# Reordering of the gated-FFN tail: tile order on the tensor and scalar engines, PSUM bank assignment for quantised-x transposes and gate outputs, and the mean used for centring

A Trainium2 kernel in raw Bass, reviewed for correctness before it was run.

## The reference

~~~python
import numpy as np
import jax
import jax.numpy as jnp
def _softmax(x, axis=-1):
    return jax.nn.softmax(x, axis=axis)
def _gelu(x):
    return jax.nn.gelu(x, approximate=True)
def _silu(x):
    return jax.nn.silu(x)
def _sigmoid(x):
    return jax.nn.sigmoid(x)
def _layernorm(x, axis=-1, eps=1e-05):
    m = jnp.mean(x, axis=axis, keepdims=True)
    v = jnp.var(x, axis=axis, keepdims=True)
    return (x - m) / jnp.sqrt(v + eps)
def _scatter_add(tgt, idx, src, axis=0):
    return tgt.at[idx].add(src)
def _segment_sum(src, seg, n):
    return jax.ops.segment_sum(src, seg, n)
kernel_name = 'mk_flamingo_gated_d1_seqx_r8_bae4a1'
def setup_inputs(seed: int=0):
    np.random.seed(seed)
    _w = jnp.asarray
    def _rec_inputs():
        import jax
        import jax.numpy as jnp
        _rk = jax.random.key(seed)
        x = 0.0003765 + 1 * jax.random.normal(jax.random.fold_in(_rk, 1), (8, 128, 256), jnp.float32)
        _lenS = 128 - jax.random.randint(jax.random.fold_in(_rk, 7), (8,), 0, max(1, 128 // 4) + 1, jnp.int32)
        _lenS2 = 128 - jax.random.randint(jax.random.fold_in(_rk, 8), (8,), 0, max(1, 128 // 4) + 1, jnp.int32)
        _ctx_2048P = jax.random.normal(jax.random.fold_in(_rk, 11), (8, 16, 256), jnp.float32)
        _ctx_2048c = jax.random.dirichlet(jax.random.fold_in(_rk, 511), 0.3 * jnp.ones((16,), jnp.float32), (8, 128))
        _ctx_2048t = jnp.einsum('bsk,bkd->bsd', _ctx_2048c, _ctx_2048P)
        _ctx_2048t = _ctx_2048t * jax.lax.rsqrt(jnp.mean(jnp.square(_ctx_2048t)) + 1e-12) * 0.953939
        ctx_2048 = -0.000292821 + 1.00034 * (_ctx_2048t + 0.3 * jax.random.normal(jax.random.fold_in(_rk, 611), (8, 128, 256), jnp.float32))
        _g = jax.random.normal(jax.random.fold_in(_rk, 9001), (2, 1), jnp.float32)
        _g = jnp.sign(_g) * jnp.maximum(jnp.abs(_g), 1.0) + (_g == 0) * 1.0
        g_xattn = _g[0]
        g_ffn = _g[1]
        return (x, ctx_2048, g_xattn, g_ffn)
    x, ctx_2048, g_xattn, g_ffn = _rec_inputs()
    def _L0_xattn_setup():
        import jax, jax.numpy as jnp
        import numpy as np
        key = jax.random.key(seed)
        k1, k2, k3, k4, k5 = jax.random.split(key, 5)
        B, D_MODEL, L = (2, 128, 256)
        HEAD_DIM = 8
        H = D_MODEL // HEAD_DIM
        return {'k': jax.random.normal(k1, (B, D_MODEL, L), dtype=jnp.float32), 'v': jax.random.normal(k2, (B, D_MODEL, L), dtype=jnp.float32), 'q': jax.random.normal(k3, (B, D_MODEL, L), dtype=jnp.float32), 'ssm_kernel': jax.random.normal(k4, (H, L), dtype=jnp.float32), 'D': jax.random.normal(k5, (H,), dtype=jnp.float32), 'head_dim': HEAD_DIM}
    _L0_xattn_all = _L0_xattn_setup()
    _L0_xattn_in = {k: v for k, v in _L0_xattn_all.items() if k in ('ssm_kernel', 'D')}
    del _L0_xattn_all
    def _L0_ffn_setup():
        import jax, jax.numpy as jnp
        import numpy as np
        EPS = 1e-05
        def _quant_weight(w):
            scale = jnp.mean(jnp.abs(w)) + EPS
            wq = jnp.clip(jnp.round(w / scale), -1.0, 1.0) * scale
            return w + jax.lax.stop_gradient(wq - w)
        def _quant_act(x):
            scale = jnp.maximum(jnp.max(jnp.abs(x), axis=-1, keepdims=True), EPS) / 127.0
            xq = jnp.clip(jnp.round(x / scale), -128.0, 127.0) * scale
            return x + jax.lax.stop_gradient(xq - x)
        def bitlinear(x, w):
            return jnp.einsum('bsi,oi->bso', _quant_act(x), _quant_weight(w))
        key = jax.random.key(seed)
        k1, k2, k3, k4 = jax.random.split(key, 4)
        d_model, d_ff = (256, 1024)
        B, S = (4, 256)
        x = jax.random.normal(k1, (B, S, d_model), dtype=jnp.float32)
        w_gate = jax.random.normal(k2, (d_ff, d_model), dtype=jnp.float32) * 0.02
        w_up = jax.random.normal(k3, (d_ff, d_model), dtype=jnp.float32) * 0.02
        w_down = jax.random.normal(k4, (d_model, d_ff), dtype=jnp.float32) * 0.02
        return {'x': x, 'w_gate': w_gate, 'w_up': w_up, 'w_down': w_down}
    _L0_ffn_all = _L0_ffn_setup()
    _L0_ffn_in = {k: v for k, v in _L0_ffn_all.items() if k in ('w_gate', 'w_up', 'w_down')}
    del _L0_ffn_all
    return {'x': x, 'ctx_2048': ctx_2048, 'g_xattn': g_xattn, 'g_ffn': g_ffn, 'L0_xattn_ssm_kernel': _L0_xattn_in['ssm_kernel'], 'L0_xattn_D': _L0_xattn_in['D'], 'L0_ffn_w_gate': _L0_ffn_in['w_gate'], 'L0_ffn_w_up': _L0_ffn_in['w_up'], 'L0_ffn_w_down': _L0_ffn_in['w_down']}
def reference(x, ctx_2048, g_xattn, g_ffn, L0_xattn_ssm_kernel, L0_xattn_D, L0_ffn_w_gate, L0_ffn_w_up, L0_ffn_w_down):
    import jax
    import jax.numpy as jnp
    def _L0_xattn_ref(k, v, q, ssm_kernel, D, head_dim):
        import jax, jax.numpy as jnp
        import numpy as np
        B, HD, L = k.shape
        H = HD // head_dim
        fft_size = 2 * L
        k_ = k.reshape(B, H, head_dim, L)
        v_ = v.reshape(B, H, head_dim, L)
        q_ = q.reshape(B, H, head_dim, L)
        kv = jnp.einsum('bhil,bhjl->bijhl', k_, v_)
        kv_f = jnp.fft.rfft(kv, n=fft_size)
        kernel_f = jnp.fft.rfft(ssm_kernel, n=fft_size)
        y = jnp.fft.irfft(kv_f * kernel_f, n=fft_size)[..., :L]
        out = y + kv * D[None, None, None, :, None]
        out = jnp.einsum('bijhl,bhil->bjhl', out, q_)
        out = jnp.transpose(out, (0, 2, 1, 3)).reshape(B, H * head_dim, L)
        return out.astype(k.dtype)
    def _L0_ffn_ref(x, w_gate, w_up, w_down):
        import jax, jax.numpy as jnp
        import numpy as np
        EPS = 1e-05
        def _quant_weight(w):
            scale = jnp.mean(jnp.abs(w)) + EPS
            wq = jnp.clip(jnp.round(w / scale), -1.0, 1.0) * scale
            return w + jax.lax.stop_gradient(wq - w)
        def _quant_act(x):
            scale = jnp.maximum(jnp.max(jnp.abs(x), axis=-1, keepdims=True), EPS) / 127.0
            xq = jnp.clip(jnp.round(x / scale), -128.0, 127.0) * scale
            return x + jax.lax.stop_gradient(xq - x)
        def bitlinear(x, w):
            return jnp.einsum('bsi,oi->bso', _quant_act(x), _quant_weight(w))
        gate = jax.nn.sigmoid(bitlinear(x, w_gate))
        up = bitlinear(x, w_up)
        h = gate * up
        return bitlinear(h, w_down)
    x = x + jnp.tanh(g_xattn[0]) * _L0_xattn_ref(ctx_2048, ctx_2048, _layernorm(x, axis=-1), L0_xattn_ssm_kernel, L0_xattn_D, 8)
    x = x + jnp.tanh(g_ffn[0]) * _L0_ffn_ref(_layernorm(x, axis=-1), L0_ffn_w_gate, L0_ffn_w_up, L0_ffn_w_down)
    return x
_drawn_inputs = setup_inputs
def setup_inputs(seed=0):
    import zlib
    import numpy as np
    out = dict(_drawn_inputs(seed))
    spreads = {}
    factors = {'L0_ffn_w_gate': 8.0, 'L0_ffn_w_up': 8.0, 'L0_ffn_w_down': 8.0}
    for name, (base, spread) in spreads.items():
        noise = np.random.default_rng([zlib.crc32(name.encode()), seed]).standard_normal(out[name].shape)
        drawn = base * np.exp(spread * noise) if base else spread * noise
        out[name] = jnp.asarray(drawn.astype(out[name].dtype))
    for name, factor in factors.items():
        out[name] = (out[name] * factor).astype(out[name].dtype)
    return out
~~~

## The kernel before

This version passed the check below.

~~~python
from contextlib import ExitStack
import concourse.bass as bass
from concourse import mybir
ALU = mybir.AluOpType
ACT = mybir.ActivationFunctionType
F32 = mybir.dt.float32
BF16 = mybir.dt.bfloat16
AX_X = mybir.AxisListType.X
LN_EPS = 1e-5
Q_EPS = 1e-5
ROUND = 12582912.0
P = 128
HD = 8
HB = HD // 2
PAIRS = 3 * HB * HB
GH = 4
def gated_block(nc, x, ctx_in, g_xattn, g_ffn, filt, D, w_gate, w_up, w_down, out):
    B, S, L = x.shape
    H = filt.shape[0]
    F = w_gate.shape[0]
    NH = 2
    BH = B // NH
    NP = B // 2
    LB = L // P
    KT = L // P
    FT = F // P
    NG = H // GH
    ROWS = LB * BH
    SLOTS = HD
    ACC = SLOTS // 4
    FW = 512
    NF = F // FW
    assert S == P and L == 2 * P and B == 8 and H * HD == P and F == 2 * FW
    with ExitStack() as ctx:
        def sb(name, shape, dt=F32):
            return ctx.enter_context(nc.sbuf_tensor(name, shape, dt))
        def ps(name, shape):
            return ctx.enter_context(nc.psum_tensor(name, shape, F32))
        def sem(name):
            return ctx.enter_context(nc.semaphore(name))
        x_sb = sb("x_sb", [P, B, L])
        ident = sb("ident", [P, P])
        flip = sb("flip", [P, P])
        identb = sb("identb", [P, P], BF16)
        skip = sb("skip", [H, 1])
        toep = sb("toep", [P, H, L])
        kT = sb("kT", [P, NH, NG, ROWS, GH, HD])
        qT = sb("qT", [P, NH, ROWS, H, HD])
        kk = sb("kk", [P, NH, NG, ROWS, GH, PAIRS])
        prod = sb("prod", [P, NH, SLOTS, ROWS, P])
        late = prod[:, 1].rearrange("p s r n -> p (s r n)")
        WN = F * L // P
        xn = late[:, WN:2 * WN].rearrange("p (b l) -> p b l", b=B)
        ctx_sb = sb("ctx_sb", [P, B, L])
        wint = [kT[:, 0].rearrange("p g r h i -> p (g r h i)").bitcast(BF16), sb("wint1", [P, WN], BF16)[:],
                sb("wint2", [P, WN], BF16)[:]]
        wgT = sb("wgT", [P, KT, F], BF16)
        wuT = sb("wuT", [P, KT, F], BF16)
        wdT = sb("wdT", [P, FT, L], BF16)
        x1 = ctx_sb
        ones = sb("ones", [P, P])
        free = kk[:, 0].rearrange("p g r h c -> p (g r h c)")
        ln2 = free[:, 0:B * L].rearrange("p (b l) -> p b l", b=B)
        xq = free[:, B * L:B * L * 3 // 2].bitcast(BF16).rearrange("p (b l) -> p b l", b=B)
        xqT = free[:, B * L * 3 // 2:2 * B * L].bitcast(BF16).rearrange("p (b k t) -> p b k t", b=B, k=KT)
        sig = sb("sig", [P, 2, FW])
        ffn = sb("ffn", [P, 2 * WN])
        hid = [ffn[:, 0:F], ffn[:, F:2 * F], free[:, 2 * B * L:2 * B * L + F], free[:, 2 * B * L + F:2 * B * L + 2 * F]]
        hq = ffn[:, 2 * F:3 * F].bitcast(BF16).rearrange("p (n f) -> p n f", n=2)
        hqT = ffn[:, 3 * F:4 * F].bitcast(BF16).rearrange("p (n f t) -> p n f t", n=2, t=P)
        wraw = [late[:, 0:WN], ffn[:, 0:WN], ffn[:, WN:2 * WN]]
        sigf = sig[:].rearrange("p n c -> p (n c)")
        filt_sb = sigf[0:H, 0:L]
        taps = sigf[0:H, L:2 * L + P]
        junk = sigf.bitcast(BF16)
        y_sb = x_sb
        gains = sb("gains", [P, 2])
        tg = sb("tg", [P, 2])
        warm = sb("warm", [P, 1])
        stats = sb("stats", [P, B, 6])
        mv = sb("mv", [P, B, 2])
        rstd = sb("rstd", [P, B])
        veps = sb("veps", [P, B])
        neghalf = sb("neghalf", [P, B])
        stats2 = sb("stats2", [P, B, 6])
        mv2 = sb("mv2", [P, B, 2])
        rstd2 = sb("rstd2", [P, B])
        veps2 = sb("veps2", [P, B])
        negmean = sb("negmean", [P, BH])
        wabs = sb("wabs", [P, 3])
        wscale = sb("wscale", [P, 3])
        winv = sb("winv", [P, 3])
        dscale = sb("dscale", [P, 1])
        roundc = sb("roundc", [P, 1])
        unround = sb("unround", [P, 1])
        amax = sb("amax", [P, B])
        xs = sb("xs", [P, B])
        xinv = sb("xinv", [P, B])
        xrec = sb("xrec", [P, B])
        gs = sb("gs", [P, B])
        us = sb("us", [P, B])
        hm = sb("hm", [P, B])
        hs = sb("hs", [P, B])
        xam = sb("xam", [P, B])
        hrec = sb("hrec", [P, B])
        hinv = sb("hinv", [P, B])
        os_ = sb("os_", [P, B])
        taps_dram = nc.dram_tensor("taps_dram", (H, P + L), F32, kind="Internal").ap()
        conv = ps("conv", [P, 3, 512])
        gate = ps("gate", [P, 512])
        up = ps("up", [P, 2, 512])
        tr = ps("tr", [P, 512])
        acc = ps("acc", [P, 512])
        early = [gate[:], up[:, 0, :], up[:, 1, :], acc[:]]
        turned = [b.bitcast(BF16) for b in early[0:3]]
        s_ctx = [sem(f"ctx_loaded{i}") for i in range(NH)]
        s_x = [sem(f"x_loaded{i}") for i in range(NH)]
        s_taps = sem("taps_loaded")
        s_skip = sem("skip_loaded")
        s_tapsz = sem("taps_cleared")
        s_tapsd = sem("taps_added")
        s_tapsw = sem("taps_written")
        s_toep = [sem(f"toep_loaded{i}") for i in range(NG)]
        s_g = sem("gains_loaded")
        s_w = [sem(f"w_loaded{i}") for i in range(3)]
        s_const = sem("constants_set")
        s_ident = sem("ident_set")
        s_tg = sem("tanh_done")
        s_st = sem("ln1_stats")
        s_mv = sem("ln1_meanvar")
        s_rs = sem("ln1_rstd")
        s_vp = sem("ln1_veps")
        s_xn = sem("ln1_done")
        s_early = sem("early_transposed")
        s_earlyc = sem("early_copied")
        s_kk0 = sem("first_pairs_formed")
        s_kk = sem("pairs_formed")
        s_conv = sem("head_convolved")
        s_prod = sem("head_products")
        s_add1 = sem("addends_halved_once")
        s_add = sem("addends_halved")
        s_wabs = sem("w_abs_summed")
        s_wsum = sem("w_abs_total")
        s_wsc = sem("w_scales")
        s_dsc = sem("down_scale")
        s_wround = sem("w_rounded")
        s_wT = sem("w_turned")
        s_wTc = sem("w_turned_copied")
        s_wint = sem("w_integers")
        s_mix = sem("pair_mixed")
        s_x1 = sem("residual_done")
        s_mv2 = sem("ln2_meanvar")
        s_ln2 = sem("x_scale_chain")
        s_gs = sem("gate_scale_done")
        s_nm = sem("negated_mean")
        s_center = sem("x1_centred")
        s_xinv = sem("x_inverse_scale")
        s_lnr = sem("x_rounded")
        s_vp2 = sem("ln2_veps")
        s_rs2 = sem("ln2_rstd")
        s_xq = sem("x_quantised")
        s_xqp = sem("xq_transposed")
        s_xqT = sem("xq_copied")
        s_gate = sem("gate_done")
        s_up = sem("up_done")
        s_sig = sem("sigmoid_done")
        s_hid = sem("hidden_done")
        s_hch = sem("hidden_scale_chain")
        s_os = sem("out_scale_done")
        s_hr = sem("hidden_rounded")
        s_hq = sem("hidden_quantised")
        s_hp = sem("hidden_transposed")
        s_hT = sem("hidden_copied")
        s_y = sem("ffn_done")
        s_scaled = sem("out_scaled")
        s_fin1 = sem("first_finals_done")
        s_fin = sem("final_done")
        s_out = sem("out_stored")
        block = ctx.enter_context(nc.Block())
        WSUM_AT = {0: 6, 1: 9, 2: 14}
        TURN_W_AT = {0: -1, 1: 1, 2: 5}
        DVE_PAIRS = {(0, 0): 1, (0, 2): 2, (1, 0): 3}
        POOL_PAIRS = {(0, 1): 1, (0, 3): 2, (1, 1): 3, (1, 2): 4, (1, 3): 5}
        MIX_AT = 2
        XQ_AT = 12
        GU_AT = {14: (0, 0), 15: (0, 1)}
        @block.sync
        def _(sp):
            def load_half(dst, src, s, done):
                sp.dma_start(dst[:, s * BH:(s + 1) * BH, :],
                             src[s * BH:(s + 1) * BH].rearrange("b p l -> p b l")).then_inc(done, 16)
            sp.dma_start(filt_sb, filt).then_inc(s_taps, 16)
            load_half(ctx_sb, ctx_in, 0, s_ctx[0])
            load_half(x_sb, x, 0, s_x[0])
            sp.wait_ge(s_tapsd, 2)
            sp.dma_start(taps_dram, taps).then_inc(s_tapsw, 16)
            load_half(ctx_sb, ctx_in, 1, s_ctx[1])
            sp.wait_ge(s_tapsw, 16)
            def load_toep(g):
                sp.dma_start(toep[:, g * GH:(g + 1) * GH], bass.AP(
                    taps_dram.tensor, g * GH * (P + L), [[1, P], [P + L, GH], [1, L]])).then_inc(s_toep[g], 16)
            def load_weight(i, w):
                sp.dma_start(wraw[i].rearrange("p (t d) -> p t d", d=w.shape[1]),
                             w.rearrange("(t p) d -> p t d", p=P)).then_inc(s_w[i], 16)
            load_toep(0)
            load_half(x_sb, x, 1, s_x[1])
            load_toep(1)
            load_weight(0, w_gate)
            load_toep(2)
            load_weight(1, w_up)
            load_toep(3)
            load_weight(2, w_down)
            for t in range(B):
                if t < BH:
                    sp.wait_ge(s_fin1, t + 1)
                else:
                    sp.wait_ge(s_fin, t + 1 - BH)
                sp.dma_start(out[t], y_sb[:, t, :]).then_inc(s_out, 16)
            sp.wait_ge(s_out, 16 * B)
        def hidden_bank(t):
            return (tr[:] if t < BH or t % 2 == 0 else conv[:, 0, :]).bitcast(BF16)
        def xq_bank(n):
            return (tr[:], conv[:, 2, :], tr[:])[n].bitcast(BF16)
        def out_bank(t):
            return (acc[:] if t < BH or t % 2 == 0 else conv[:, 1, :])[:, 0:L]
        def gate_bank(n):
            return gate[:] if n < NF * BH or n % 2 == 0 else conv[:, 2, :]
        def mix_bank(p):
            return (acc[:], tr[:], conv[:, 0, :], conv[:, 1, :])[p]
        def form_pairs(eng, s, g):
            kg = kT[:, s, g].rearrange("p r h i -> p (r h) i")
            og = kk[:, s, g].rearrange("p r h c -> p (r h) c")
            n = ROWS * GH
            for blk, i0, j0 in ((0, 0, 0), (1, HB, HB), (2, 0, HB)):
                o = og[:, :, blk * HB * HB:(blk + 1) * HB * HB].rearrange("p n (i j) -> p n i j", i=HB)
                a = kg[:, :, i0:i0 + HB].unsqueeze(3).to_broadcast([P, n, HB, HB])
                b = kg[:, :, j0:j0 + HB].unsqueeze(2).to_broadcast([P, n, HB, HB])
                last = eng.tensor_tensor(o, a, b, ALU.mult)
            return last
        @block.gpsimd
        def _(pool):
            pool.dma_start(skip[:], D.unsqueeze(1)).then_inc(s_skip, 16)
            nc.gpsimd.memset(ident[:], 0.0).then_inc(s_const, 1)
            nc.gpsimd.memset(identb[:], 0.0).then_inc(s_const, 1)
            nc.gpsimd.memset(flip[:], 0.0).then_inc(s_const, 1)
            pool.wait_ge(s_const, 3)
            nc.gpsimd.affine_select(out=ident[:], in_=ident[:], compare_op=ALU.not_equal, fill=1.0,
                                    base=0, pattern=[[-1, P]], channel_multiplier=1).then_inc(s_ident, 1)
            nc.gpsimd.affine_select(out=identb[:], in_=identb[:], compare_op=ALU.not_equal, fill=1.0,
                                    base=0, pattern=[[-1, P]], channel_multiplier=1).then_inc(s_ident, 1)
            nc.gpsimd.affine_select(out=flip[:], in_=flip[:], compare_op=ALU.not_equal, fill=1.0,
                                    base=1 - P, pattern=[[1, P]], channel_multiplier=1).then_inc(s_ident, 1)
            pool.dma_start(gains[:, 0:1], g_xattn.unsqueeze(0).to_broadcast([P, 1])).then_inc(s_g, 16)
            pool.dma_start(gains[:, 1:2], g_ffn.unsqueeze(0).to_broadcast([P, 1])).then_inc(s_g, 16)
            nc.gpsimd.memset(neghalf[:], -0.5).then_inc(s_const, 1)
            nc.gpsimd.memset(ones[:], 1.0).then_inc(s_const, 1)
            pool.wait_ge(s_const, 5)
            def rstd_of_half(s):
                pool.wait_ge(s_vp, s + 1)
                half = slice(s * BH, (s + 1) * BH)
                nc.gpsimd.tensor_tensor(rstd[:, half], veps[:, half], neghalf[:, half], ALU.pow).then_inc(s_rs, 1)
            def pairs(s, g):
                form_pairs(nc.gpsimd, s, g).then_inc(s_kk, 1)
            halved = [0]
            def halve(s, h0, n=GH):
                pool.wait_ge(s_prod, s * H + h0 + n)
                c = slice(h0 * HD, (h0 + n) * HD)
                lo = prod[:, s, 0:4, :, c].rearrange("p s r (h a j) -> p (s r) h a j", a=2, j=HB)
                hi = prod[:, s, 4:8, :, c].rearrange("p s r (h a j) -> p (s r) h a j", a=2, j=HB)
                for a in range(2):
                    nc.gpsimd.tensor_tensor(lo[:, :, :, a], lo[:, :, :, a], hi[:, :, :, 1 - a], ALU.add).then_inc(s_add1, 1)
                halved[0] += 1
                pool.wait_ge(s_add1, 2 * halved[0])
                nc.gpsimd.tensor_tensor(prod[:, s, 0:2, :, c], prod[:, s, 0:2, :, c], prod[:, s, 2:4, :, c],
                                        ALU.add).then_inc(s_add, 1)
            def rstd_of(n, b0, nb):
                pool.wait_ge(s_vp2, n + 1)
                nc.gpsimd.tensor_tensor(rstd2[:, b0:b0 + nb], veps2[:, b0:b0 + nb], neghalf[:, 0:nb],
                                        ALU.pow).then_inc(s_rs2, 1)
            def integers(t):
                pool.wait_ge(s_hr, t + 1)
                if t >= 2:
                    pool.wait_ge(s_hp, t - 1)
                nc.gpsimd.tensor_scalar(hq[:, t % 2, :], hid[t % 4], -ROUND, 1.0, ALU.add,
                                        ALU.mult).then_inc(s_hq, 1)
            def add_residual(t):
                pool.wait_ge(s_scaled, t + 1)
                nc.gpsimd.tensor_tensor(y_sb[:, t], y_sb[:, t], x1[:, t], ALU.add).then_inc(s_fin1, 1)
            def centre(b0, nb):
                for b in range(b0, b0 + nb):
                    nc.gpsimd.tensor_scalar(ln2[:, b], x1[:, b], mv2[:, b, 0:1], 1.0, ALU.subtract,
                                            ALU.mult).then_inc(s_center, 1)
            def round_x(n, b0, nb):
                pool.wait_ge(s_xinv, n + 1)
                for b in range(b0, b0 + nb):
                    nc.gpsimd.tensor_scalar(ln2[:, b], ln2[:, b], xinv[:, b:b + 1], ROUND, ALU.mult,
                                            ALU.add).then_inc(s_lnr, 1)
                pool.wait_ge(s_lnr, b0 + nb)
                nc.gpsimd.tensor_scalar(xq[:, b0:b0 + nb].rearrange("p b l -> p (b l)"),
                                        ln2[:, b0:b0 + nb].rearrange("p b l -> p (b l)"), -ROUND, 1.0, ALU.add,
                                        ALU.mult).then_inc(s_xq, 1)
            rstd_of_half(0)
            pool.wait_ge(s_earlyc, 2)
            pairs(0, 1)
            pairs(0, 3)
            rstd_of_half(1)
            pool.wait_ge(s_earlyc, 4)
            pairs(1, 1)
            halve(0, 0)
            halve(0, 4)
            halve(0, 8)
            halve(0, 12, 2)
            halve(0, 14, 2)
            pairs(1, 2)
            pairs(1, 3)
            rstd_of(0, 0, 4)
            halve(1, 0)
            halve(1, 4)
            halve(1, 8)
            halve(1, 12, 2)
            halve(1, 14, 2)
            integers(0)
            rstd_of(1, 4, 2)
            centre(4, 2)
            integers(1)
            rstd_of(2, 6, 2)
            centre(6, 2)
            round_x(1, 4, 2)
            add_residual(0)
            integers(2)
            add_residual(1)
            integers(3)
            round_x(2, 6, 2)
            add_residual(2)
            integers(4)
            add_residual(3)
            for t in range(5, B):
                integers(t)
        @block.scalar
        def _(act):
            def copy_k(n, s, lb):
                act.wait_ge(s_early, n + 1)
                nc.scalar.copy(kT[:, s, :, lb * BH:(lb + 1) * BH].rearrange("p g b h i -> p b g (h i)"),
                               early[n % 4].rearrange("p (b g c) -> p b g c", b=BH, g=NG)).then_inc(s_earlyc, 1)
            def copy_q(n, s, lb):
                act.wait_ge(s_early, n + 1)
                nc.scalar.copy(qT[:, s, lb * BH:(lb + 1) * BH].rearrange("p b h i -> p (b h i)"),
                               early[n % 4]).then_inc(s_earlyc, 1)
            def sum_abs(i):
                act.wait_ge(s_w[i], 16)
                if i:
                    act.wait_ge(s_wabs, i)
                else:
                    act.wait_ge(s_tapsw, 16)
                nc.scalar.activation(junk, wraw[i], ACT.Abs, accum_out=wabs[:, i:i + 1]).then_inc(s_wabs, 1)
            def round_weight(i):
                act.wait_ge(s_wsc, 2 * (i + 1))
                nc.scalar.activation(wraw[i], wraw[i], ACT.Identity, bias=roundc[:],
                                     scale=winv[:, i:i + 1]).then_inc(s_wround, 1)
            def sign_weight(i):
                act.wait_ge(s_wround, i + 1)
                if i == 0:
                    act.wait_ge(s_kk, NG // 2)
                    act.wait_ge(s_kk0, NG // 2)
                nc.scalar.activation(wint[i], wraw[i], ACT.Sign, bias=unround[:]).then_inc(s_wint, 1)
            def copy_weight(i):
                for c in range(2):
                    n = 2 * i + c
                    act.wait_ge(s_wT, n + 1)
                    dst = (wgT, wuT)[i][:, c, :] if i < 2 else \
                        wdT[:, c * 4:(c + 1) * 4, :].rearrange("p f o -> p (f o)")
                    nc.scalar.copy(dst, turned[n % 3]).then_inc(s_wTc, 1)
            act.wait_ge(s_tapsz, 3)
            nc.scalar.activation(warm[:], roundc[:], ACT.Sigmoid)
            for lb in range(LB):
                copy_k(lb, 0, lb)
            for lb in range(LB):
                copy_k(2 + lb, 1, lb)
            act.wait_ge(s_g, 32)
            nc.scalar.activation(tg[:], gains[:], ACT.Tanh).then_inc(s_tg, 1)
            act.wait_ge(s_tapsz, 3)
            for lb in range(LB):
                copy_q(4 + lb, 0, lb)
            sum_abs(0)
            for lb in range(LB):
                copy_q(6 + lb, 1, lb)
            sum_abs(1)
            round_weight(0)
            sign_weight(0)
            sum_abs(2)
            round_weight(1)
            sign_weight(1)
            copy_weight(0)
            round_weight(2)
            sign_weight(2)
            copy_weight(1)
            copy_weight(2)
            act.wait_ge(s_nm, 1)
            for b in range(BH):
                nc.scalar.activation(ln2[:, b], x1[:, b], ACT.Identity, bias=negmean[:, b:b + 1]).then_inc(s_center, 1)
            act.wait_ge(s_xinv, 1)
            for b in range(BH):
                nc.scalar.activation(ln2[:, b], ln2[:, b], ACT.Identity, bias=roundc[:],
                                     scale=xinv[:, b:b + 1]).then_inc(s_lnr, 1)
            act.wait_ge(s_lnr, BH)
            nc.scalar.activation(xq[:, 0:BH].rearrange("p b l -> p (b l)"), ln2[:, 0:BH].rearrange("p b l -> p (b l)"),
                                 ACT.Identity, bias=unround[:]).then_inc(s_xq, 1)
            def copy_xq(n, b0, nb):
                act.wait_ge(s_xqp, n + 1)
                nc.scalar.copy(xqT[:, b0:b0 + nb].rearrange("p b k t -> p (b k t)"), xq_bank(n)[:, 0:nb * L]).then_inc(s_xqT, 1)
            def sigmoid(t):
                for f in range(NF):
                    n = NF * t + f
                    act.wait_ge(s_gate, n + 1)
                    if n >= 2:
                        act.wait_ge(s_hid, n - 1)
                    nc.scalar.activation(sig[:, n % 2, :], gate_bank(n), ACT.Sigmoid,
                                         scale=gs[:, t:t + 1]).then_inc(s_sig, 1)
            def round_hidden(t):
                act.wait_ge(s_hch, 4 * (t + 1))
                nc.scalar.activation(hid[t % 4], hid[t % 4], ACT.Identity, bias=roundc[:],
                                     scale=hinv[:, t:t + 1]).then_inc(s_hr, 1)
            def copy_hidden(t):
                act.wait_ge(s_hp, t + 1)
                if t >= 2:
                    act.wait_ge(s_y, t - 1)
                nc.scalar.copy(hqT[:, t % 2].rearrange("p f t -> p (f t)"), hidden_bank(t)).then_inc(s_hT, 1)
            def scale_out(t):
                act.wait_ge(s_y, t + 1)
                act.wait_ge(s_os, t + 1)
                act.wait_ge(s_x1, t // 2 + 1)
                nc.scalar.activation(y_sb[:, t], out_bank(t), ACT.Identity, scale=os_[:, t:t + 1]).then_inc(s_scaled, 1)
            act.wait_ge(s_wabs, 3)
            act.wait_ge(s_gs, 1)
            copy_xq(0, 0, 4)
            sigmoid(0)
            sigmoid(1)
            round_hidden(0)
            copy_hidden(0)
            sigmoid(2)
            round_hidden(1)
            copy_hidden(1)
            scale_out(0)
            sigmoid(3)
            round_hidden(2)
            copy_xq(1, 4, 2)
            scale_out(1)
            copy_hidden(2)
            round_hidden(3)
            act.wait_ge(s_gs, 2)
            sigmoid(4)
            copy_hidden(3)
            scale_out(2)
            sigmoid(5)
            round_hidden(4)
            scale_out(3)
            copy_xq(2, 6, 2)
            act.wait_ge(s_gs, 3)
            sigmoid(6)
            copy_hidden(4)
            round_hidden(5)
            sigmoid(7)
            copy_hidden(5)
            round_hidden(6)
            round_hidden(7)
            copy_hidden(6)
            copy_hidden(7)
        @block.vector
        def _(dve):
            nc.vector.memset(taps, 0.0).then_inc(s_tapsz, 1)
            nc.vector.memset(roundc[:], ROUND).then_inc(s_tapsz, 1)
            nc.vector.memset(unround[:], -ROUND).then_inc(s_tapsz, 1)
            dve.wait_ge(s_taps, 16)
            dve.wait_ge(s_skip, 16)
            dve.wait_ge(s_tapsz, 3)
            nc.vector.tensor_copy(taps[:, 0:L], filt_sb[:, ::-1]).then_inc(s_tapsd, 1)
            dve.wait_ge(s_tapsd, 1)
            nc.vector.tensor_tensor(taps[:, L - 1:L], taps[:, L - 1:L], skip[:], ALU.add).then_inc(s_tapsd, 1)
            def ln_stats(s):
                half = slice(s * BH, (s + 1) * BH)
                dve.wait_ge(s_x[s], 16)
                for b in range(s * BH, (s + 1) * BH):
                    nc.vector.bn_stats(stats[:, b], x_sb[:, b]).then_inc(s_st, 1)
                dve.wait_ge(s_st, (s + 1) * BH)
                for b in range(s * BH, (s + 1) * BH):
                    nc.vector.bn_aggr(mv[:, b], stats[:, b]).then_inc(s_mv, 1)
                dve.wait_ge(s_mv, (s + 1) * BH)
                nc.vector.tensor_scalar(veps[:, half], mv[:, half, 1], LN_EPS, None, ALU.add).then_inc(s_vp, 1)
            def ln_apply(s):
                dve.wait_ge(s_rs, s + 1)
                for b in range(s * BH, (s + 1) * BH):
                    nc.vector.tensor_scalar(xn[:, b].rearrange("p (a l) -> p a l", a=LB)[:, :, ::-1],
                                            x_sb[:, b].rearrange("p (a l) -> p a l", a=LB), mv[:, b, 0:1],
                                            rstd[:, b:b + 1], ALU.subtract, ALU.mult).then_inc(s_xn, 1)
            ln_stats(0)
            dve.wait_ge(s_earlyc, 2)
            form_pairs(nc.vector, 0, 0).then_inc(s_kk0, 1)
            ln_apply(0)
            form_pairs(nc.vector, 0, 2).then_inc(s_kk0, 1)
            ln_stats(1)
            def products(s, h):
                n = s * H + h
                dve.wait_ge(s_conv, n + 1)
                z = conv[:, n % 3, 0:ROWS * PAIRS].rearrange("p (r c) -> p r c", r=ROWS)
                zac = z[:, :, 0:2 * HB * HB].rearrange("p r (i j) -> p r i j", i=HD)
                zb = z[:, :, 2 * HB * HB:PAIRS].rearrange("p r (i j) -> p r i j", i=HB)
                q = qT[:, s, :, h]
                pr = prod[:, s, :, :, h * HD:(h + 1) * HD].rearrange("p s r j -> p r s j")
                nc.vector.tensor_tensor(pr[:, :, :, 0:HB], q.unsqueeze(3).to_broadcast([P, ROWS, HD, HB]),
                                        zac, ALU.mult)
                nc.vector.tensor_tensor(pr[:, :, 0:HB, HB:HD], q[:, :, 0:HB].unsqueeze(3).to_broadcast([P, ROWS, HB, HB]),
                                        zb, ALU.mult)
                nc.vector.tensor_tensor(pr[:, :, HB:HD, HB:HD], q[:, :, HB:HD].unsqueeze(3).to_broadcast([P, ROWS, HB, HB]),
                                        zb.rearrange("p r i j -> p r j i"), ALU.mult).then_inc(s_prod, 1)
            def weight_scale(i):
                dve.wait_ge(s_wsum, i + 1)
                c = slice(i, i + 1)
                nc.vector.tensor_scalar(wscale[:, c], tr[:, c], 1.0 / (F * L), Q_EPS, ALU.mult, ALU.add).then_inc(s_wsc, 1)
                dve.wait_ge(s_wsc, 2 * i + 1)
                nc.vector.reciprocal(winv[:, c], wscale[:, c]).then_inc(s_wsc, 1)
            dve.wait_ge(s_earlyc, 6)
            for h in range(H):
                if h == 3:
                    ln_apply(1)
                if h == 9:
                    form_pairs(nc.vector, 1, 0).then_inc(s_kk0, 1)
                for i in range(3):
                    if h == WSUM_AT[i] + 1:
                        weight_scale(i)
                products(0, h)
            dve.wait_ge(s_tg, 1)
            nc.vector.tensor_tensor(dscale[:], wscale[:, 2:3], tg[:, 1:2], ALU.mult).then_inc(s_dsc, 1)
            dve.wait_ge(s_wint, 1)
            def residual(p):
                dve.wait_ge(s_mix, p + 1)
                two = slice(2 * p, 2 * p + 2)
                nc.vector.scalar_tensor_tensor(
                    out=x1[:, two].rearrange("p b l -> p (b l)"), in0=mix_bank(p), scalar=tg[:, 0:1],
                    in1=x_sb[:, two].rearrange("p b l -> p (b l)"), op0=ALU.mult, op1=ALU.add).then_inc(s_x1, 1)
                dve.wait_ge(s_x1, p + 1)
                for b in (2 * p, 2 * p + 1):
                    nc.vector.bn_stats(stats2[:, b], x1[:, b]).then_inc(s_mv2, 1)
            def mean_var(b0, nb):
                dve.wait_ge(s_mv2, 2 * b0 + nb)
                for b in range(b0, b0 + nb):
                    nc.vector.bn_aggr(mv2[:, b], stats2[:, b]).then_inc(s_mv2, 1)
                dve.wait_ge(s_mv2, 2 * (b0 + nb))
                nc.vector.tensor_scalar(veps2[:, b0:b0 + nb], mv2[:, b0:b0 + nb, 1], LN_EPS, None, ALU.add).then_inc(s_vp2, 1)
            ln2_steps = [0]
            def x_scales(n, b0, nb):
                bs = slice(b0, b0 + nb)
                def step(ins):
                    ins.then_inc(s_ln2, 1)
                    ln2_steps[0] += 1
                    dve.wait_ge(s_ln2, ln2_steps[0])
                dve.wait_ge(s_center, b0 + nb)
                step(nc.vector.tensor_reduce(amax[:, bs], ln2[:, bs], AX_X, ALU.max, apply_absolute_value=True))
                dve.wait_ge(s_rs2, n + 1)
                step(nc.vector.tensor_tensor(xam[:, bs], amax[:, bs], rstd2[:, bs], ALU.mult))
                step(nc.vector.tensor_scalar(xs[:, bs], xam[:, bs], Q_EPS, 1.0 / 127, ALU.max, ALU.mult))
                step(nc.vector.reciprocal(xrec[:, bs], xs[:, bs]))
                nc.vector.tensor_tensor(xinv[:, bs], xrec[:, bs], rstd2[:, bs], ALU.mult).then_inc(s_xinv, 1)
                nc.vector.tensor_scalar(gs[:, bs], xs[:, bs], wscale[:, 0:1], None, ALU.mult).then_inc(s_gs, 1)
                step(nc.vector.tensor_scalar(us[:, bs], xs[:, bs], wscale[:, 1:2], None, ALU.mult))
            def hidden(t):
                for f in range(NF):
                    n = NF * t + f
                    dve.wait_ge(s_sig, n + 1)
                    dve.wait_ge(s_up, n + 1)
                    if t >= 4:
                        dve.wait_ge(s_hq, t - 3)
                    elif n == 0:
                        dve.wait_ge(s_wint, 3)
                    nc.vector.tensor_tensor(hid[t % 4][:, f * FW:(f + 1) * FW], up[:, n % 2, :],
                                            sig[:, n % 2, :], ALU.mult).then_inc(s_hid, 1)
                dve.wait_ge(s_hid, NF * (t + 1))
                c = slice(t, t + 1)
                def step(k, ins):
                    ins.then_inc(s_hch, 1)
                    dve.wait_ge(s_hch, 4 * t + k)
                dve.wait_ge(s_ln2, us_ready[t])
                step(1, nc.vector.tensor_reduce(hm[:, c], hid[t % 4], AX_X, ALU.max, apply_absolute_value=True))
                step(2, nc.vector.tensor_scalar(hs[:, c], hm[:, c], us[:, c], Q_EPS, ALU.mult, ALU.max))
                step(3, nc.vector.reciprocal(hrec[:, c], hs[:, c]))
                nc.vector.tensor_scalar(hinv[:, c], hrec[:, c], us[:, c], 127.0, ALU.mult, ALU.mult).then_inc(s_hch, 1)
                nc.vector.tensor_scalar(os_[:, c], hs[:, c], dscale[:], 1.0 / 127, ALU.mult, ALU.mult).then_inc(s_os, 1)
            def final(t):
                dve.wait_ge(s_y, t + 1)
                dve.wait_ge(s_os, t + 1)
                nc.vector.scalar_tensor_tensor(
                    out=y_sb[:, t], in0=out_bank(t), scalar=os_[:, t:t + 1],
                    in1=x1[:, t], op0=ALU.mult, op1=ALU.add).then_inc(s_fin, 1)
            us_ready = {}
            for k in range(H):
                products(1, k)
                if k == MIX_AT:
                    residual(0)
                if k == MIX_AT + 1:
                    residual(1)
                    mean_var(0, 4)
                    nc.vector.tensor_scalar(negmean[:], mv2[:, 0:BH, 0], -1.0, None, ALU.mult).then_inc(s_nm, 1)
                if k == MIX_AT + 4:
                    x_scales(0, 0, 4)
                    us_ready |= {t: ln2_steps[0] for t in range(4)}
            hidden(0)
            hidden(1)
            residual(2)
            mean_var(4, 2)
            residual(3)
            mean_var(6, 2)
            hidden(2)
            x_scales(1, 4, 2)
            us_ready |= {t: ln2_steps[0] for t in (4, 5)}
            hidden(3)
            x_scales(2, 6, 2)
            us_ready |= {t: ln2_steps[0] for t in (6, 7)}
            hidden(4)
            hidden(5)
            hidden(6)
            final(4)
            hidden(7)
            final(5)
            final(6)
            final(7)
        @block.tensor
        def _(pe):
            def turn_input(n, src, b0, lb):
                if n >= 4:
                    pe.wait_ge(s_earlyc, n - 3)
                for i in range(BH):
                    block_in = src[:, b0 + i, lb * P:(lb + 1) * P]
                    last = nc.tensor.transpose(early[n % 4][:, i * P:(i + 1) * P], block_in, ident[:])
                last.then_inc(s_early, 1)
            pe.wait_ge(s_ident, 3)
            pe.wait_ge(s_ctx[0], 16)
            for lb in range(LB):
                turn_input(lb, ctx_sb, 0, lb)
            pe.wait_ge(s_ctx[1], 16)
            for lb in range(LB):
                turn_input(2 + lb, ctx_sb, BH, lb)
            def convolve(s, h):
                n = s * H + h
                if h % GH == 0:
                    g = h // GH
                    if s == 0:
                        pe.wait_ge(s_toep[g], 16)
                    if (s, g) in DVE_PAIRS:
                        pe.wait_ge(s_kk0, DVE_PAIRS[s, g])
                    else:
                        pe.wait_ge(s_kk, POOL_PAIRS[s, g])
                if n >= 3:
                    pe.wait_ge(s_prod, n - 2)
                z = conv[:, n % 3, 0:ROWS * PAIRS]
                pairs = kk[:, s, h // GH, :, h % GH, :]
                half = BH * PAIRS
                nc.tensor.matmul(z[:, half:2 * half], toep[:, h, 0:P], pairs[:, 0:BH], start=True, stop=False,
                                 skip_group_check=True)
                nc.tensor.matmul(z, toep[:, h, P:L], pairs, start=False, stop=True,
                                 skip_group_check=True).then_inc(s_conv, 1)
            def sum_weight(i):
                pe.wait_ge(s_wabs, i + 1)
                pe.wait_ge(s_const, 5)
                if i:
                    pe.wait_ge(s_wsc, 2 * i - 1)
                nc.tensor.matmul(tr[:, i:i + 1], ones[:], wabs[:, i:i + 1], start=True, stop=True).then_inc(s_wsum, 1)
            def turn_weight(i):
                pe.wait_ge(s_wint, i + 1)
                for c in range(2):
                    n = 2 * i + c
                    if n >= 3:
                        pe.wait_ge(s_wTc, n - 2)
                    for q in range(8):
                        if i < 2:
                            src = wint[i][:, q * L + c * P:q * L + (c + 1) * P]
                        else:
                            f, o = c * 4 + q // 2, q % 2
                            src = wint[i][:, o * F + f * P:o * F + (f + 1) * P]
                        last = nc.tensor.transpose(turned[n % 3][:, q * P:(q + 1) * P], src, identb[:])
                    last.then_inc(s_wT, 1)
            pe.wait_ge(s_xn, BH)
            for lb in range(LB):
                turn_input(4 + lb, xn, 0, lb)
            for h in range(H):
                convolve(0, h)
                if h == 5:
                    pe.wait_ge(s_xn, 2 * BH)
                    for lb in range(LB):
                        turn_input(6 + lb, xn, BH, lb)
                for i in range(3):
                    if h == WSUM_AT[i]:
                        sum_weight(i)
            pe.wait_ge(s_earlyc, 8)
            turn_weight(0)
            def mix(p):
                s = p // 2
                pe.wait_ge(s_add, (NG + 1) * (s + 1))
                dst = mix_bank(p)
                for i in range(2):
                    for lb in range(LB):
                        c = (i * LB + lb) * P
                        for a in range(ACC):
                            last = nc.tensor.matmul(dst[:, c:c + P], prod[:, s, a, lb * BH + 2 * (p % 2) + i, :], flip[:],
                                                    start=(a == 0), stop=(a == ACC - 1))
                last.then_inc(s_mix, 1)
            def turn_xq(n, b0, nb):
                pe.wait_ge(s_xq, n + 1)
                if n == 2:
                    pe.wait_ge(s_hT, BH)
                for b in range(nb):
                    for k in range(KT):
                        c = (b * KT + k) * P
                        last = nc.tensor.transpose(xq_bank(n)[:, c:c + P], xq[:, b0 + b, k * P:(k + 1) * P], identb[:])
                last.then_inc(s_xqp, 1)
            def gate_up(t, fs=range(NF)):
                if t in (0, 4, 6):
                    pe.wait_ge(s_xqT, {0: 1, 4: 2, 6: 3}[t])
                if t == 0:
                    pe.wait_ge(s_wTc, 6)
                for f in fs:
                    n = NF * t + f
                    if n:
                        pe.wait_ge(s_sig, n if n <= NF * BH else n - 1)
                    for k in range(KT):
                        last = nc.tensor.matmul(gate_bank(n), xqT[:, t, k, :], wgT[:, k, f * FW:(f + 1) * FW],
                                                start=(k == 0), stop=(k == KT - 1))
                    last.then_inc(s_gate, 1)
                    if n >= 2:
                        pe.wait_ge(s_hid, n - 1)
                    for k in range(KT):
                        last = nc.tensor.matmul(up[:, n % 2, :], xqT[:, t, k, :], wuT[:, k, f * FW:(f + 1) * FW],
                                                start=(k == 0), stop=(k == KT - 1))
                    last.then_inc(s_up, 1)
            def turn_hidden(t):
                pe.wait_ge(s_hq, t + 1)
                for f in range(FT):
                    last = nc.tensor.transpose(hidden_bank(t)[:, f * P:(f + 1) * P], hq[:, t % 2, f * P:(f + 1) * P], identb[:])
                last.then_inc(s_hp, 1)
            def down(t):
                pe.wait_ge(s_hT, t + 1)
                if 0 < t <= BH:
                    pe.wait_ge(s_scaled, t)
                elif t > BH + 1:
                    pe.wait_ge(s_fin, t - 1 - BH)
                elif t == 0:
                    pe.wait_ge(s_x1, 2)
                for f in range(FT):
                    last = nc.tensor.matmul(out_bank(t), hqT[:, t % 2, f, :], wdT[:, f, :],
                                            start=(f == 0), stop=(f == FT - 1))
                last.then_inc(s_y, 1)
            for k in range(H):
                convolve(1, k)
                for i in range(3):
                    if k == TURN_W_AT[i]:
                        turn_weight(i)
                if k == MIX_AT:
                    mix(0)
                if k == MIX_AT + 1:
                    mix(1)
                if k == XQ_AT:
                    turn_xq(0, 0, 4)
                if k in GU_AT:
                    t, f = GU_AT[k]
                    gate_up(t, [f])
            gate_up(1)
            pe.wait_ge(s_prod, 2 * H)
            mix(2)
            mix(3)
            turn_hidden(0)
            gate_up(2)
            down(0)
            pe.wait_ge(s_hT, 1)
            turn_hidden(1)
            gate_up(3)
            down(1)
            turn_xq(1, 4, 2)
            pe.wait_ge(s_hT, 2)
            turn_hidden(2)
            gate_up(4)
            down(2)
            pe.wait_ge(s_hT, 3)
            turn_hidden(3)
            gate_up(5)
            down(3)
            turn_xq(2, 6, 2)
            pe.wait_ge(s_xqT, 3)
            gate_up(6)
            turn_hidden(4)
            down(4)
            gate_up(7)
            pe.wait_ge(s_x1, 4)
            turn_hidden(5)
            down(5)
            pe.wait_ge(s_hT, 5)
            turn_hidden(6)
            down(6)
            pe.wait_ge(s_hT, 6)
            turn_hidden(7)
            down(7)
_INS = ['x', 'ctx_2048', 'g_xattn', 'g_ffn', 'L0_xattn_ssm_kernel', 'L0_xattn_D', 'L0_ffn_w_gate', 'L0_ffn_w_up',
        'L0_ffn_w_down']
def kernel(**inputs):
    import numpy as np
    import concourse.bacc as bacc
    from concourse.bass_utils import run_bass_kernel_spmd
    nc = bacc.Bacc("TRN2", target_bir_lowering=False, num_devices=1)
    arrays, args = {}, []
    for name in _INS:
        a = np.ascontiguousarray(inputs[name])
        arrays[name] = a
        args.append(nc.dram_tensor(name, a.shape, mybir.dt.from_np(a.dtype), kind="ExternalInput").ap())
    x = inputs['x']
    args.append(nc.dram_tensor("out", x.shape, F32, kind="ExternalOutput").ap())
    gated_block(nc, *args)
    r = run_bass_kernel_spmd(nc, [arrays], core_ids=[0])
    return r.results[0]["out"]
~~~

## The change

The change starts each tile's gate and up projections ahead of the previous tiles' hidden transposes and down projections, so that the tensor engine has work while the scalar and GpSimd engines quantise. All quantised-x transposes go through the `tr` bank. That frees `conv[:, 2, :]` to serve as the second gate bank from the third tile on. The negated mean is now computed in `mean_var` for every batch group, so GpSimd centres with the same operand as the scalar engine.

~~~diff
--- before.py
+++ after.py
@@ -85,9 +85,9 @@
         stats2 = sb("stats2", [P, B, 6])
         mv2 = sb("mv2", [P, B, 2])
         rstd2 = sb("rstd2", [P, B])
         veps2 = sb("veps2", [P, B])
-        negmean = sb("negmean", [P, BH])
+        negmean = sb("negmean", [P, B])
         wabs = sb("wabs", [P, 3])
         wscale = sb("wscale", [P, 3])
         winv = sb("winv", [P, 3])
         dscale = sb("dscale", [P, 1])
@@ -111,8 +111,9 @@
         up = ps("up", [P, 2, 512])
         tr = ps("tr", [P, 512])
         acc = ps("acc", [P, 512])
         early = [gate[:], up[:, 0, :], up[:, 1, :], acc[:]]
+        trb = tr[:].bitcast(BF16)
         turned = [b.bitcast(BF16) for b in early[0:3]]
         s_ctx = [sem(f"ctx_loaded{i}") for i in range(NH)]
         s_x = [sem(f"x_loaded{i}") for i in range(NH)]
         s_taps = sem("taps_loaded")
@@ -218,14 +219,12 @@
                 sp.dma_start(out[t], y_sb[:, t, :]).then_inc(s_out, 16)
             sp.wait_ge(s_out, 16 * B)
         def hidden_bank(t):
             return (tr[:] if t < BH or t % 2 == 0 else conv[:, 0, :]).bitcast(BF16)
-        def xq_bank(n):
-            return (tr[:], conv[:, 2, :], tr[:])[n].bitcast(BF16)
         def out_bank(t):
             return (acc[:] if t < BH or t % 2 == 0 else conv[:, 1, :])[:, 0:L]
         def gate_bank(n):
-            return gate[:] if n < NF * BH or n % 2 == 0 else conv[:, 2, :]
+            return gate[:] if n < 2 * NF or n % 2 == 0 else conv[:, 2, :]
         def mix_bank(p):
             return (acc[:], tr[:], conv[:, 0, :], conv[:, 1, :])[p]
         def form_pairs(eng, s, g):
             kg = kT[:, s, g].rearrange("p r h i -> p (r h) i")
@@ -285,11 +284,12 @@
                                         ALU.mult).then_inc(s_hq, 1)
             def add_residual(t):
                 pool.wait_ge(s_scaled, t + 1)
                 nc.gpsimd.tensor_tensor(y_sb[:, t], y_sb[:, t], x1[:, t], ALU.add).then_inc(s_fin1, 1)
-            def centre(b0, nb):
+            def centre(n, b0, nb):
+                pool.wait_ge(s_nm, n + 1)
                 for b in range(b0, b0 + nb):
-                    nc.gpsimd.tensor_scalar(ln2[:, b], x1[:, b], mv2[:, b, 0:1], 1.0, ALU.subtract,
+                    nc.gpsimd.tensor_scalar(ln2[:, b], x1[:, b], negmean[:, b:b + 1], 1.0, ALU.add,
                                             ALU.mult).then_inc(s_center, 1)
             def round_x(n, b0, nb):
                 pool.wait_ge(s_xinv, n + 1)
                 for b in range(b0, b0 + nb):
@@ -320,12 +320,12 @@
             halve(1, 12, 2)
             halve(1, 14, 2)
             integers(0)
             rstd_of(1, 4, 2)
-            centre(4, 2)
+            centre(1, 4, 2)
             integers(1)
             rstd_of(2, 6, 2)
-            centre(6, 2)
+            centre(2, 6, 2)
             round_x(1, 4, 2)
             add_residual(0)
             integers(2)
             add_residual(1)
@@ -406,9 +406,9 @@
             nc.scalar.activation(xq[:, 0:BH].rearrange("p b l -> p (b l)"), ln2[:, 0:BH].rearrange("p b l -> p (b l)"),
                                  ACT.Identity, bias=unround[:]).then_inc(s_xq, 1)
             def copy_xq(n, b0, nb):
                 act.wait_ge(s_xqp, n + 1)
-                nc.scalar.copy(xqT[:, b0:b0 + nb].rearrange("p b k t -> p (b k t)"), xq_bank(n)[:, 0:nb * L]).then_inc(s_xqT, 1)
+                nc.scalar.copy(xqT[:, b0:b0 + nb].rearrange("p b k t -> p (b k t)"), trb[:, 0:nb * L]).then_inc(s_xqT, 1)
             def sigmoid(t):
                 for f in range(NF):
                     n = NF * t + f
                     act.wait_ge(s_gate, n + 1)
@@ -435,28 +435,28 @@
             copy_xq(0, 0, 4)
             sigmoid(0)
             sigmoid(1)
             round_hidden(0)
+            sigmoid(2)
             copy_hidden(0)
-            sigmoid(2)
             round_hidden(1)
+            sigmoid(3)
+            scale_out(0)
             copy_hidden(1)
-            scale_out(0)
-            sigmoid(3)
             round_hidden(2)
             copy_xq(1, 4, 2)
             scale_out(1)
+            act.wait_ge(s_gs, 2)
+            sigmoid(4)
             copy_hidden(2)
             round_hidden(3)
-            act.wait_ge(s_gs, 2)
-            sigmoid(4)
+            sigmoid(5)
+            scale_out(2)
             copy_hidden(3)
-            scale_out(2)
-            sigmoid(5)
             round_hidden(4)
-            scale_out(3)
             copy_xq(2, 6, 2)
             act.wait_ge(s_gs, 3)
+            scale_out(3)
             sigmoid(6)
             copy_hidden(4)
             round_hidden(5)
             sigmoid(7)
@@ -545,8 +545,9 @@
                 for b in range(b0, b0 + nb):
                     nc.vector.bn_aggr(mv2[:, b], stats2[:, b]).then_inc(s_mv2, 1)
                 dve.wait_ge(s_mv2, 2 * (b0 + nb))
                 nc.vector.tensor_scalar(veps2[:, b0:b0 + nb], mv2[:, b0:b0 + nb, 1], LN_EPS, None, ALU.add).then_inc(s_vp2, 1)
+                nc.vector.tensor_scalar(negmean[:, b0:b0 + nb], mv2[:, b0:b0 + nb, 0], -1.0, None, ALU.mult).then_inc(s_nm, 1)
             ln2_steps = [0]
             def x_scales(n, b0, nb):
                 bs = slice(b0, b0 + nb)
                 def step(ins):
@@ -597,9 +598,8 @@
                     residual(0)
                 if k == MIX_AT + 1:
                     residual(1)
                     mean_var(0, 4)
-                    nc.vector.tensor_scalar(negmean[:], mv2[:, 0:BH, 0], -1.0, None, ALU.mult).then_inc(s_nm, 1)
                 if k == MIX_AT + 4:
                     x_scales(0, 0, 4)
                     us_ready |= {t: ln2_steps[0] for t in range(4)}
             hidden(0)
@@ -703,14 +703,14 @@
                                                     start=(a == 0), stop=(a == ACC - 1))
                 last.then_inc(s_mix, 1)
             def turn_xq(n, b0, nb):
                 pe.wait_ge(s_xq, n + 1)
-                if n == 2:
-                    pe.wait_ge(s_hT, BH)
+                if n:
+                    pe.wait_ge(s_hT, 2 * n)
                 for b in range(nb):
                     for k in range(KT):
                         c = (b * KT + k) * P
-                        last = nc.tensor.transpose(xq_bank(n)[:, c:c + P], xq[:, b0 + b, k * P:(k + 1) * P], identb[:])
+                        last = nc.tensor.transpose(trb[:, c:c + P], xq[:, b0 + b, k * P:(k + 1) * P], identb[:])
                 last.then_inc(s_xqp, 1)
             def gate_up(t, fs=range(NF)):
                 if t in (0, 4, 6):
                     pe.wait_ge(s_xqT, {0: 1, 4: 2, 6: 3}[t])
@@ -718,9 +718,9 @@
                     pe.wait_ge(s_wTc, 6)
                 for f in fs:
                     n = NF * t + f
                     if n:
-                        pe.wait_ge(s_sig, n if n <= NF * BH else n - 1)
+                        pe.wait_ge(s_sig, n if n <= 2 * NF else n - 1)
                     for k in range(KT):
                         last = nc.tensor.matmul(gate_bank(n), xqT[:, t, k, :], wgT[:, k, f * FW:(f + 1) * FW],
                                                 start=(k == 0), stop=(k == KT - 1))
                     last.then_inc(s_gate, 1)
@@ -764,26 +764,24 @@
             gate_up(1)
             pe.wait_ge(s_prod, 2 * H)
             mix(2)
             mix(3)
+            gate_up(2)
             turn_hidden(0)
-            gate_up(2)
             down(0)
+            gate_up(3)
             pe.wait_ge(s_hT, 1)
             turn_hidden(1)
-            gate_up(3)
             down(1)
             turn_xq(1, 4, 2)
-            pe.wait_ge(s_hT, 2)
+            gate_up(4)
             turn_hidden(2)
-            gate_up(4)
             down(2)
+            gate_up(5)
             pe.wait_ge(s_hT, 3)
             turn_hidden(3)
-            gate_up(5)
             down(3)
             turn_xq(2, 6, 2)
-            pe.wait_ge(s_xqT, 3)
             gate_up(6)
             turn_hidden(4)
             down(4)
             gate_up(7)
~~~

## The check

The check is the build for the chip, then a run in the instruction-level simulator with its race detector on. The run must end, and the outputs must be finite and agree with the reference within bounds. The ways it can end:

A. it passes
B. a data race: two accesses to the same memory (SBUF, PSUM or DRAM) that nothing orders, a PSUM bank conflict among them
C. a semaphore race: a wait that different increments can meet, or an increment or clear that is not ordered with a wait and can change what the wait sees
D. deadlock or hang: instructions wait on each other for ever, whether the build finds the cycle, the simulator stops, or the run times out
E. NaN or inf turns up in an output or on the way
F. wrong values: finite, but they differ from the reference by more than the check allows
G. a read of memory that was never written or still holds another tile's data, or an access out of bounds
H. the build refuses the kernel: no space, an operand or instruction that the hardware rules do not allow, or a check of the builder such as low-precision accumulation
I. the chip stops the program with an error

## The review, before the run

**Gate banks (most changed, so first).** `gate_bank(n)` now moves to `conv[:, 2, :]` at n=5, because `n < 2 * NF` covers n=0..3 and n=4 is even.
- The last earlier user of that bank is convolution 29 (29 % 3 = 2), read by `products`. `pe.wait_ge(s_prod, 2 * H)` stands before `gate_up(2)`, so the bank is free. `mix(2)` and `mix(3)` use conv 0 and 1.
- The wait is `n if n <= 2 * NF else n - 1`. n=4 reuses `gate` after n=3 and waits for 4.
- n=5 is the first use of conv 2. n=6 reuses `gate` after n=4 and waits for 5. n=7 reuses conv 2 after n=5 and waits for 6.
- Every reuse is covered exactly. The `up` and `sig` waits on `s_hid` are unchanged.

**The `tr` bank (least trust).** It now carries xq and hidden transposes alternately. In PE order:
- xq0: follows `mix(1)`, whose read by `residual(1)` precedes `s_xq` 1.
- hidden 0: `copy_xq(0)` is covered by `s_xqT` 1 in `gate_up(0)`.
- hidden 1: `pe.wait_ge(s_hT, 1)`.
- xq1: `pe.wait_ge(s_hT, 2 * n)` gives 2.
- hidden 2: the explicit `s_hT` 2 wait is gone, but `gate_up(4)` now comes first and waits for `s_xqT` 2.
- hidden 3: `s_hT` 3.
- xq2: `s_hT` 4.
- hidden 4: `gate_up(6)` waits for `s_xqT` 3, so the deleted separate wait was redundant.
- hidden 6: `s_hT` 5. Hidden 5 and 7 use conv 0, behind `s_x1` 4 and `s_hT` 6.

The widths agree: 4·256 bf16 fill 2 KiB, and later groups use 512 columns on both sides.

**Deadlock.** Both reordered streams were walked together.
- `sigmoid(2)` precedes `copy_hidden(0)` on ACT, and `gate_up(2)` precedes `turn_hidden(0)` on PE.
- `sigmoid(3)` and `scale_out(0)` precede `copy_hidden(1)`. PE issues `down(0)`, `gate_up(3)`, `turn_hidden(1)`, which matches.
- `down(1)` needs `s_scaled` 1, already given.
- `turn_xq(1)` needs Pool's `round_x(1)`, hence `x_scales(1)`. That follows `hidden(2)` on DVE and needs `gate_up(2)` and Pool's `centre(1, 4, 2)`.
- `copy_xq(1)` comes before `sigmoid(4)`, so `gate_up(4)` can start. `copy_hidden(2)` follows, and it feeds `down(2)`.
- `gate_up(5)` n=10 needs `s_hid` 9 from `hidden(4)`, which waits for `s_hq` 1 and `x_scales(2)`. The latter waits for `s_center` 8, which Pool raises after `integers(1)`.
- `scale_out(2)` precedes `copy_hidden(3)`, so `down(3)` gets `s_scaled` 3. `scale_out(3)` precedes `sigmoid(6)`, and `down(4)` gets 4.
- Pool's `add_residual(2)` needs `scale_out(2)`, which does not depend on Pool's later `integers(4)`.

No cycle was found. From `gate_up(7)` on, the order is the old one.

**`s_nm` and `negmean`.** `mean_var` runs three times and each run adds one. ACT waits for 1; `centre(1,…)` and `centre(2,…)` wait for 2 and 3.
- The write follows `dve.wait_ge(s_mv2, 2 * (b0 + nb))`, whose counts are 8, 12 and 16.
- Groups write disjoint columns, so ACT's reads of columns 0–3 do not meet later writes.
- `s_center` is raised by ACT and then Pool. `x_scales(0)` sees ACT's 4 before DVE can raise `s_nm` to 2, so the two sources stay ordered.

**Other buffers, safe.** `hqT` is reused behind `s_y` t−1, `hq` behind `s_hp` t−1, and `hid[t % 4]` behind `s_hq` t−3. `acc` is reused behind `s_scaled` or `s_fin`, and `y_sb` is written after `s_x1`.

**Space.** `negmean` grows by 16 bytes per partition. The SBUF total is near 207.7 kB, against roughly 208 KiB (212,992 bytes) that the Trainium skill's "SBUF — State Buffer" page calls usable. PSUM stays at eight banks.

**Accumulation bits.** The first gate matmul in conv 2 has `start=(k == 0)`, as the mixes on conv 0 and 1 already did after convolutions.

**Numerics.** `x1 + (-mean)` equals `x1 - mean` in fp32. Gate scales are guarded by `s_gs` 2 and 3 before `sigmoid(4)` and `sigmoid(6)`.

Chances: A 93%, B 2.5%, C 1%, D 1.5%, E 0.3%, F 0.7%, G 0.3%, H 0.5%, I 0.2%.

Forecast: A

## The result

The version passed the check.

## Which parts matter

Each of these was run through the same check:

- the change without its part at lines 439 to 549 (from `copy_hidden(0)`) of the kernel before: deadlocked ("DeadlockException: Deadlock detected! / simulate(): machine quiescent with 43 timeline(s) still parked — deadlock: /   core 0 I-1049: parked on DeviceAcquire { device: Engine { engine: PE, component: WAIT_STAGE }, role: OTHER, parts: DeviceParts { mask: 65535, mode: 0 } }")
- the change without its part at lines 601 to 708 (from `nc.vector.tensor_scalar(negmean[:], mv2[:, 0:BH, 0], -1.0, None, ALU.m`) of the kernel before: was refused by the build ("AssertionError: tensor_scalar free size mismatch: AP[0] has 8 elements per partition, AP[1] has 4 elements per partition /   line 812, in kernel: gated_block(nc, *args) /   line 468, in gated_block: @block.vector")

## Why

The version passed with the race detector on. The orderings below come from reading the code.

**The `tr` bank.** All quantised-x transposes now share `tr` with the hidden transposes of tiles 0 to 4 and 6, so each PE write must follow the last read of the previous contents.
- `down(1)` stands before `turn_xq(1, 4, 2)`, and its `pe.wait_ge(s_hT, t + 1)` already needs `s_hT` 2. `down(3)` needs 4 before `turn_xq(2, 6, 2)`. The new `pe.wait_ge(s_hT, 2 * n)` asks for the same values.
- In the other direction, `gate_up(4)` now stands before `turn_hidden(2)` and waits for `s_xqT` 2. `gate_up(6)` stands before `turn_hidden(4)` and waits for 3.
- With `turn_hidden(2)` still ahead of `gate_up(4)`, nothing would have kept it behind `copy_xq(1, 4, 2)`, and PE could have overwritten `tr` during that copy (not run).

**Gate banks.** n=0 to 3 use `gate`; from n=4, even n use `gate` and odd n use `conv[:, 2, :]`.
- The wait `n if n <= 2 * NF else n - 1` gives 4 at n=4 and 5 at n=6, which is what those reuses of `gate` need. n=7 waits for 6, the sigmoid of n=5.
- `pe.wait_ge(s_prod, 2 * H)` before `mix(2)` frees `conv[:, 2, :]`.
- The new wait with the old bank rule would have let n=5 write `gate` while the sigmoid of n=4 was still pending (not run).

**`negmean`.** The write follows `veps2`, so `s_vp2` does not cover it. `pool.wait_ge(s_nm, n + 1)` does, because `mean_var` raises `s_nm` once per call, three calls in all. The groups write disjoint columns. GpSimd now adds the negated mean where it used to subtract the mean, and the outputs stayed within bounds.

**Engine order.** On ACT, `copy_xq(1, 4, 2)` stands before `sigmoid(4)`; on PE, `turn_xq(1, 4, 2)` stands before `gate_up(4)`, which waits for that copy. Were `sigmoid(4)` placed first, ACT would wait for `gate_up(4)` while `gate_up(4)` waited for a copy later in ACT's stream (not run).

**The two partial runs.**
- The part at lines 439 to 549 holds both the new ACT order and the `negmean` write added to `mean_var`. With it left out, the old write is still deleted, so nothing raises `s_nm`. `act.wait_ge(s_nm, 1)` stands before ACT's centring and can never be met. On DVE, `x_scales(0, 0, 4)` then waits for `s_center` 4 after `products(1, 6)`, and on PE `convolve(1, 10)` waits for `s_prod` 24, before `turn_xq(0, 0, 4)` is reached. That alone accounts for the deadlock; the message names PE's wait stage and no semaphore.
- The part at lines 601 to 708 holds the deletion of the old `negmean` write and the changed `s_hT` wait. The restored line writes all 8 columns of `negmean[:]` from 4 values, and the build refused that size mismatch. Nothing was simulated.

**Not settled.** No run isolates the ACT order. Walking the old ACT order against the new PE order finds no cycle: `gate_up(2)` can finish before `sigmoid(2)`, since n=5 needs only `s_sig` 4. That was not run. No run tests `2 * n` by itself; by the code it is redundant. No run shows whether the new order is faster.

## On a chip

No chip run is shown. The Trainium skill's "PSUM — Partial Sum Buffer" page says that a TensorE write overlapping another engine's access to the same bank and quadrant raises `PSUM_COLLISION` and can give wrong data, so the reuse of `tr`, `gate` and `conv[:, 2, :]` is where a chip run would test the ordering read from the code. Any gain in time is likewise unmeasured.

## The review in hindsight

The forecast was right. What decided it was listing the `tr` users in PE order and naming a wait for each, above all that `gate_up(4)` now comes before `turn_hidden(2)` and waits for `s_xqT` 2, together with the joint walk of the PE and ACT streams.

One point can be made sharper. For "hidden 1", "xq1", "hidden 3" and "xq2" the review credits the explicit `s_hT` waits, but `down(0)` to `down(3)` already wait for the same counts earlier in PE's order. The waits named do cover those reuses, but they are not the only cover.

The review counted the three increments of `s_nm` against its waits. That count also explains the deadlock of the version whose `mean_var` write was left out.

## What to carry to other kernels

When a bank takes on a second kind of user, list its writes in issue order and find, for each, the wait that covers the last read; after a reorder that wait may sit inside another helper, as in `gate_up` and `down` here. When a write that raises a semaphore moves, count its increments again and check that the old one is gone: here, the run without the new write (and without the new ACT order) deadlocked, and the run that kept the old write was refused for its size. When a partial run leaves out several edits at once, find which edit is enough to explain the failure before crediting the others.
